# A change to a kernel

A Trainium2 kernel in Tile for eight cores. Each change is traced through the code before it is run; then its result is given, and at the end why.

## The inputs

From the reference program:

~~~python
kernel_name = 'mk_conv_preact_d2_conv_nchw512_2547f3'
~~~

The reference program's inputs, by name, type and shape, before any split over the cores:

~~~text
x: bfloat16 [4, 512, 64, 64]
L0_conv_norm_g: bfloat16 [512]
L0_conv_norm_b: bfloat16 [512]
L0_conv_in_proj_w: bfloat16 [512, 128]
L0_conv_conv_w: bfloat16 [256, 4]
L0_conv_conv_b: bfloat16 [256]
L0_conv_x_proj_w: bfloat16 [40, 256]
L0_conv_dt_proj_w: bfloat16 [256, 8]
L0_conv_dt_proj_b: bfloat16 [256]
L0_conv_A_log: bfloat16 [256, 16]
L0_conv_D_param: bfloat16 [256]
L0_conv_out_proj_w: bfloat16 [128, 256]
L0_conv_proj_w: bfloat16 [512, 512]
L0_conv_proj_b: bfloat16 [512]
L0_conv_skip_scale: bfloat16 [1]
L1_conv_w_qkv: bfloat16 [1536, 512]
L1_conv_b_qkv: bfloat16 [1536]
L1_conv_w_out: bfloat16 [512, 512]
L1_conv_b_out: bfloat16 [512]
~~~

## The kernel

This version passes the check below.

~~~python
import concourse.bass as bass
from concourse import mybir
F32 = mybir.dt.float32
BF = mybir.dt.bfloat16
A = mybir.AluOpType
AF = mybir.ActivationFunctionType
AX = mybir.AxisListType
GROUPS = [list(range(8))]
NB, L, BLK, NBLK, CH, NCH, CT, NS = 4, 4096, 1024, 4, 2048, 2, 256, 16
TT = BLK // 128
WAIT = 7
VMUL = (1, 4, 6)
EXPSET = "natural_log_exp_and_others"
def input_shard_spec():
    return {}
def kernel(tc, ins, outs):
    with tc.manual_schedule(engines={mybir.EngineType.Activation, mybir.EngineType.Pool, mybir.EngineType.SP}):
        _kernel(tc, ins, outs)
def _kernel(tc, ins, outs):
    nc = tc.nc
    from contextlib import ExitStack
    with ExitStack() as es:
        wp = es.enter_context(tc.tile_pool(name="wp", bufs=1))
        sp = es.enter_context(tc.tile_pool(name="sp", bufs=1))
        pp = es.enter_context(tc.psum_pool(name="pp", bufs=1))
        _body(tc, nc, ins, outs[0], wp, sp, pp)
def _body(tc, nc, ins, out, wp, sp, pp):
    v, s, g, t, sy = nc.vector, nc.scalar, nc.gpsimd, nc.tensor, nc.sync
    xv = ins["x"][:, :, :, :].rearrange("b c h w -> b c (h w)")
    ov = out[:, :, :, :].rearrange("b c h w -> b c (h w)")
    pid = sy.partition_id()
    hoff = (pid & 1) * 128
    ooff = 128 - hoff
    def W(shape, name, dt=BF):
        return wp.tile(shape, dt, name=name)
    def S(shape, name, bufs=1, dt=BF, tag=None):
        return sp.tile(shape, dt, name=name, tag=tag or name, bufs=bufs)
    wide = [True]
    turn = [0, 0]
    RING = ("m", "hp", "la", "m", "hp", "lb")
    def bank(tag, shape=(128, 512), dt=F32):
        if wide[0]:
            turn[0] += 1
            tag = RING[turn[0] % len(RING)]
        return pp.tile(list(shape), dt, name=tag, tag=tag, bufs=1 if tag[0] == "l" else 2)
    def M():
        return bank("m")
    def MB():
        return bank("m", (128, 8, 128), BF)
    def LM(lane):
        return bank("l" + lane)
    def LMB(lane):
        return bank("l" + lane, (128, 8, 128), BF)
    def evict(dst, src, func=AF.Copy, bias=None):
        turn[1] += 1
        if wide[0] and turn[1] % 2:
            if func == AF.Relu:
                v.tensor_scalar(dst, src, 0.0, None, A.max)
            elif func == AF.Identity:
                v.tensor_scalar(dst, src, bias, None, A.add)
            else:
                v.tensor_copy(dst, src)
        elif func == AF.Identity:
            s.activation(dst, src, func, bias=bias)
        else:
            s.activation(dst, src, func)
    def tok_load(b):
        xt = S([128, 4, NCH, CT], "xt", 2)
        for k in range(NCH):
            src = xv[b].rearrange("(ck p) l -> p ck l", p=128)
            sy.dma_start(out=xt[:, :, k, :], in_=src[:, :, bass.ds(pid * CT + k * CH, CT)])
        return xt
    xts = {0: tok_load(0)}
    busy = [False]
    def exchange(stream, full, pairs, **how):
        while busy[0]:
            yield
        busy[0] = True
        with tc.collective(replica_groups=GROUPS, shared_outs=[full], sems=1, stream=stream) as cc:
            yield
            inc = 0
            for dst, src in pairs:
                inc += cc.remote_dma_broadcast_einops(dst, src, remote_sem=cc.sems[0], exact_deps=True, **how)
            cc.wait_inc(cc.sems[0], inc, acquire=[full])
        busy[0] = False
    GATHER = dict(repeat="R p f -> S p R f")
    SCATTER = dict(rearrange="R p S i -> S p R i")
    def group_stats(st6, nm, lane):
        mv = S([128, 4, 2], "mv", 2, F32)
        for ck in range(4):
            v.bn_aggr(mv[:, ck, :], st6[:, ck].rearrange("p a b -> p (a b)"))
        my = S([128, 4, 2], "my" + nm, 2, F32)
        sq = S([128, 4], "sq4", 2, F32)
        v.tensor_tensor(sq[:], mv[:, :, 0], mv[:, :, 0], A.mult)
        v.tensor_copy(my[:, :, 0], mv[:, :, 0])
        v.tensor_tensor(my[:, :, 1], sq[:], mv[:, :, 1], A.add)
        sg = S([128, 8, 8], "sg" + nm, 2, F32)
        yield from exchange(lane, sg[:], [(sg[:], my[:].rearrange("p a b -> p (a b)"))], **GATHER)
        yield WAIT
        ps = LM(lane)
        for r in range(8):
            t.matmul(ps[:, 0:8], gm[:], sg[:, r, :], start=r == 0, stop=r == 7)
        yield
        gs = S([128, 4, 2], "gs", 2, F32)
        v.tensor_copy(gs[:], ps[:, 0:8].rearrange("p (a b) -> p a b", b=2))
        ab = S([128, 2, 4], "ab" + nm, 2, F32)
        var = S([128, 4], "var4", 2, F32)
        v.tensor_tensor(var[:], gs[:, :, 0], gs[:, :, 0], A.mult)
        v.tensor_tensor(var[:], gs[:, :, 1], var[:], A.subtract)
        yield
        s.activation(var[:], var[:], AF.Ln, bias=eps5[:, 0:1])
        s.activation(ab[:, 0, :], var[:], AF.Exp, scale=-0.5)
        v.scalar_tensor_tensor(ab[:, 1, :], gs[:, :, 0], -1.0, ab[:, 0, :], A.mult, A.mult)
        yield ab
    xns, xncs = {}, {}
    def front(b):
        if b not in xts:
            xts[b] = tok_load(b)
            yield 3
        xt = xts[b]
        xt3 = xt[:].rearrange("p c k i -> p c (k i)")
        ab = None
        st6 = S([128, 4, 1, 6], "st6", 2, F32)
        for ck in range(4):
            v.bn_stats(st6[:, ck, 0, :], xt3[:, ck, :])
        for r in group_stats(st6, "x", "a"):
            if r is None or isinstance(r, int):
                yield r
            else:
                ab = r
        xf = S([128, 4, 512], "xf", tag="a4")
        for ck in range(4):
            v.tensor_scalar(xf[:, ck, :], xt3[:, ck, :], ab[:, 0, ck : ck + 1], ab[:, 1, ck : ck + 1], A.mult, A.add)
        yield
        pm = LM("a")
        for ck in range(4):
            t.matmul(pm[:], ones[:], xf[:, ck, :], start=ck == 0, stop=ck == 3)
        yield
        mb = S([128, 512], "mb")
        s.activation(mb[:], pm[:], AF.Copy)
        var = S([128, 512], "varx", 1, F32, tag="a2")
        s.activation(var[:], pm[:], AF.Square)
        pe = LM("a")
        for ck in range(4):
            sq = S([128, 512], "xsq", 2)
            v.tensor_tensor(sq[:], xf[:, ck, :], xf[:, ck, :], A.mult)
            t.matmul(pe[:], ones[:], sq[:], start=ck == 0, stop=ck == 3)
        yield
        v.tensor_tensor(var[:], pe[:], var[:], A.subtract)
        yield
        s.activation(var[:], var[:], AF.Ln, bias=eps5[:, 0:1])
        v.tensor_tensor(xf[:], xf[:], mb[:].unsqueeze(1).broadcast_to([128, 4, 512]), A.subtract)
        rs = S([128, 512], "rs", tag="mb")
        s.activation(rs[:], var[:], AF.Exp, scale=-0.5)
        yield
        v.tensor_tensor(xf[:], xf[:], rs[:].unsqueeze(1).broadcast_to([128, 4, 512]), A.mult)
        yield
        xd = S([128, 4, 2, 512], "xd", 2)
        for ck in range(4):
            v.tensor_scalar(xd[:, ck, 0, :], xf[:, ck, :], ngf[:, ck : ck + 1], nbf[:, ck : ck + 1], A.mult, A.add)
        if b == 0:
            v.tensor_copy(xd[:, :, 1, :], xd[:, :, 0, :])
        else:
            yield
            s.activation(xd[:, :, 1, :], xd[:, :, 0, :], AF.Copy)
        xns[b] = xd
        yield
        xnc = S([128, 3 + L], "xnc", 2)
        v.memset(xnc[:, 0:3], 0.0)
        dst = xnc[:, 3 : 3 + L].rearrange("p (k r i) -> p k r i", k=NCH, r=8)
        src = xd[:].rearrange("p c d (k i) -> p k (c d) i", k=NCH)
        yield from exchange("a", xnc[:], [(dst[:, k], src[:, k]) for k in range(NCH)], **SCATTER)
        xncs[b] = xnc
        yield
    front0 = front(0)
    next(front0)
    def load(shape, name, src, dt=BF):
        tl = W(shape, name, dt)
        sy.dma_start(out=tl[:], in_=src)
        return tl
    def early_load(shape, name, tag, bufs, src):
        tl = S(shape, name, bufs, tag=tag)
        sy.dma_start(out=tl[:], in_=src)
        return tl
    inw = [
        early_load([128, 128], "inw0", "ht", 3, ins["L0_conv_in_proj_w"][bass.ds(hoff, 128), :]),
        early_load([128, 128], "inw1", "ht", 3, ins["L0_conv_in_proj_w"][bass.ds(ooff, 128), :]),
        early_load([128, 128], "inwz", "ht", 3, ins["L0_conv_in_proj_w"][bass.ds(hoff + 256, 128), :]),
    ]
    offs = [hoff, ooff]
    cw = [load([128, 4], f"cw{i}", ins["L0_conv_conv_w"][bass.ds(o, 128), :]) for i, o in enumerate(offs)]
    def col(name, key, off):
        return load([128, 1], name, ins[key][bass.ds(off, 128)].unsqueeze(1))
    cb = [col(f"cb{i}", "L0_conv_conv_b", o) for i, o in enumerate(offs)]
    xp = [early_load([40, 128], f"xp{i}", "ub", 8, ins["L0_conv_x_proj_w"][:, bass.ds(o, 128)]) for i, o in enumerate(offs)]
    dtw = load([128, 8], "dtw", ins["L0_conv_dt_proj_w"][bass.ds(hoff, 128), :])
    dtb = col("dtb", "L0_conv_dt_proj_b", hoff)
    alog = load([128, 16], "alog", ins["L0_conv_A_log"][bass.ds(hoff, 128), :])
    dpar = col("dpar", "L0_conv_D_param", hoff)
    def ch4(name, key):
        return load([128, 4], name, ins[key][:].rearrange("(k p) -> p k", p=128))
    ng = ch4("ng", "L0_conv_norm_g")
    nb = ch4("nb", "L0_conv_norm_b")
    pb = ch4("pb", "L0_conv_proj_b")
    bo = ch4("bo", "L1_conv_b_out")
    bv = load([128, 4], "bv", ins["L1_conv_b_qkv"][1024:1536].rearrange("(k p) -> p k", p=128))
    skb = load([128, 1], "skb", ins["L0_conv_skip_scale"][:].unsqueeze(0).broadcast_to([128, 1]))
    bqk = W([128, 1024], "bqk")
    g.memset(bqk[:], 0.0)
    sy.dma_start(out=bqk[0:1, :], in_=ins["L1_conv_b_qkv"][0:1024].unsqueeze(0))
    opw = load([128, 256], "opw", ins["L0_conv_out_proj_w"][:, :])
    def load_rows(key, k0=0, n=4):
        src = ins[key][:, :].rearrange("(k p) c -> p k c", p=128)
        tl = S([128, n, 512], "stg", tag="jc")
        sy.dma_start(out=tl[:], in_=src[:, k0 : k0 + n, :])
        return tl
    s.preload_act_table_set(EXPSET)
    idn = W([128, 128], "idn")
    g.memset(idn[:], 1.0)
    g.affine_select(idn[:], idn[:], pattern=[[-1, 128]], compare_op=A.is_equal, fill=0.0, base=0, channel_multiplier=1)
    ones = W([128, 128], "ones")
    g.memset(ones[:], 1.0 / 512)
    e0 = W([128, 128], "e0")
    g.memset(e0[:], 0.0)
    g.memset(e0[0:1, :], 1.0)
    gm = W([128, 128], "gm", F32)
    g.memset(gm[:], 1.0 / 128)
    gmv = gm[:].rearrange("p (a b) -> p a b", b=16)
    g.affine_select(gmv, gmv, pattern=[[-16, 8], [0, 16]], compare_op=A.is_ge, fill=0.0, base=0, channel_multiplier=1)
    g.affine_select(gmv, gmv, pattern=[[16, 8], [0, 16]], compare_op=A.is_ge, fill=0.0, base=15, channel_multiplier=-1)
    eps5 = W([128, 1], "eps5", F32)
    g.memset(eps5[:], 1e-5)
    one1 = W([128, 1], "one1", F32)
    g.memset(one1[:], 1.0)
    mt = W([128, 4, 128], "mt")
    g.memset(mt[:], 0.0)
    def f32col(name, src, n=1):
        tl = W([128, n], name, F32)
        v.tensor_copy(tl[:], src[:])
        return tl
    cwf = [f32col(f"cwf{i}", cw[i], 4) for i in range(2)]
    cbf = [f32col(f"cbf{i}", cb[i]) for i in range(2)]
    dtbf = f32col("dtbf", dtb)
    ngf, nbf = f32col("ngf", ng, 4), f32col("nbf", nb, 4)
    bof, bvf = f32col("bof", bo, 4), f32col("bvf", bv, 4)
    an = W([128, 16], "an", F32)
    s.activation(an[:], alog[:], AF.Exp)
    v.tensor_scalar(an[:], an[:], -1.0, None, A.mult)
    ddiag = W([128, 128], "ddiag")
    v.tensor_scalar(ddiag[:], idn[:], dpar[:, 0:1], None, A.mult)
    sdiag = W([128, 128], "sdiag")
    v.tensor_scalar(sdiag[:], idn[:], skb[:, 0:1], None, A.mult)
    wx, wc, xpt = [], [], []
    for hf in range(2):
        ws = S([128, 4, 128], f"ws{hf}", tag="ja" if hf else "jb")
        for j in range(4):
            v.tensor_scalar(ws[:, j, :], inw[hf][:], cwf[hf][:, j : j + 1], None, A.mult)
        ps = MB()
        for j in range(4):
            t.transpose(ps[:, j, :], ws[:, j, :], idn[:])
        tl = W([128, 4, 128], f"wx{hf}")
        v.tensor_copy(tl[:], ps[:, 0:4, :])
        wx.append(tl)
    ps = MB()
    t.transpose(ps[:, 0, :], inw[2][:], idn[:])
    for hf in range(2):
        t.transpose(ps[:, 1 + hf, 0:40], xp[hf][:], idn[0:40, 0:40])
    t.transpose(ps[0:8, 3, :], dtw[:], idn[:])
    wz = W([128, 128], "wz")
    v.tensor_copy(wz[:], ps[:, 0, :])
    for hf in range(2):
        tl = W([128, 32], f"xpt{hf}")
        v.tensor_copy(tl[:], ps[:, 1 + hf, 8:40])
        xpt.append(tl)
    dtwt = W([8, 128], "dtwt")
    v.tensor_copy(dtwt[:], ps[0:8, 3, :])
    ps = M()
    for hf in range(2):
        t.matmul(ps[:, hf * 128 : hf * 128 + 128], xp[hf][0:8, :], dtwt[:], start=True, stop=True)
    for hf in range(2):
        tl = W([128, 128], f"wc{hf}")
        v.tensor_copy(tl[:], ps[:, hf * 128 : hf * 128 + 128])
        wc.append(tl)
    opt = W([128, 2, 128], "opt")
    prt = W([128, 4, 512], "prt")
    qkt = W([128, 4, 1536], "qkt")
    wot = W([128, 4, 512], "wot")
    pbias = W([128, 4], "pbias", F32)
    def weights_job():
        ps = LMB("b")
        for h in range(2):
            t.transpose(ps[:, h, :], opw[:, h * 128 : h * 128 + 128], idn[:])
        yield
        s.activation(opt[:], ps[:, 0:2, :], AF.Copy)
        def flip(dst, src, r0, o0):
            ps = LMB("b")
            for o in range(2):
                for ck in range(4):
                    t.transpose(ps[:, o * 4 + ck, :], src[:, r0 + o, ck * 128 : ck * 128 + 128], idn[:])
            yield
            s.activation(dst[:, :, o0 * 128 : o0 * 128 + 256].rearrange("p c (o f) -> p o c f", o=2), ps[:].rearrange("p (o c) f -> p o c f", o=2), AF.Copy)
        raw = S([128, 4, 512], "prraw", tag="ja")
        prw = load_rows("L0_conv_proj_w")
        for o2 in range(2):
            yield from flip(raw, prw, o2 * 2, o2 * 2)
        psb = LM("b")
        for ot in range(4):
            for ck in range(4):
                t.matmul(psb[:, ot : ot + 1], raw[:, ck, ot * 128 : ot * 128 + 128], nb[:, ck : ck + 1], start=ck == 0, stop=ck == 3)
        yield
        v.tensor_tensor(pbias[:], psb[:, 0:4], pb[:], A.add)
        gt = S([128, 4, 512], "prg", tag="jb")
        for ck in range(4):
            v.tensor_scalar(gt[:, ck, :], raw[:, ck, :], ngf[:, ck : ck + 1], None, A.mult)
        yield
        psw = LM("b")
        for ck in range(4):
            t.matmul(psw[:], ones[:], gt[:, ck, :], start=ck == 0, stop=ck == 3)
        yield
        for ck in range(4):
            v.tensor_tensor(prt[:, ck, :], gt[:, ck, :], psw[:], A.subtract)
        yield
        for o2 in range(6):
            if o2 % 2 == 0:
                qkw = load_rows("L1_conv_w_qkv", o2 * 2, 4)
            yield from flip(qkt, qkw, (o2 % 2) * 2, o2 * 2)
        wow = load_rows("L1_conv_w_out")
        wo2 = S([128, 4, 512], "wo2", tag="ja")
        for o in range(4):
            s.activation(wo2[:, o, :].rearrange("q (h d) -> q h d", h=8), wow[:, o, :].rearrange("q (d h) -> q h d", h=8), AF.Copy)
        yield
        for o2 in range(2):
            yield from flip(wot, wo2, o2 * 2, o2 * 2)
    preps = {}
    def prep(b, k):
        xnc = xncs[b]
        xc = [S([128, BLK], f"xc{i}", 2 - i) for i in range(2)]
        zs = S([128, BLK], "zs", 2)
        o = k * BLK
        def fill(lhs, rhs):
            out = []
            for q in range(2):
                ps = M()
                m = len(lhs)
                for j in range(m):
                    t.matmul(ps[:], lhs[j], rhs(j, q), start=j == 0, stop=j == m - 1)
                out.append(ps)
            return out
        def half(x, q):
            return x[:, q * 512 : q * 512 + 512]
        def conv(hf):
            return fill([wx[hf][:, j, :] for j in range(4)], lambda j, q: xnc[:, o + q * 512 + j : o + q * 512 + j + 512])
        def brows():
            out = []
            for q in range(2):
                pb_ = M()
                for hf in range(2):
                    t.matmul(pb_[0:16, :], xpt[hf][:, 0:16], half(xc[hf], q), start=hf == 0, stop=hf == 1)
                out.append(pb_)
            return out
        def bstore(ps):
            br = S([16, BLK], "br")
            for q in range(2):
                s.activation(half(br, q), ps[q][0:16, :], AF.Copy)
            bd = nc.dram_tensor(f"bd{b}_{k}", [16, BLK], BF)
            return lambda: (sy.dma_start(out=bd[:, :], in_=br[:]), bd)[1]
        early = (b, k) == (0, 0)
        ps = conv(0)
        yield
        for q in range(2):
            s.activation(half(xc[0], q), ps[q][:], AF.Silu, bias=cbf[0][:, 0:1])
        ps = conv(1)
        yield
        for q in range(2):
            s.activation(half(xc[1], q), ps[q][:], AF.Silu, bias=cbf[1][:, 0:1])
        if early:
            bd = bstore(brows())()
        ps = fill([wz[:]], lambda j, q: xnc[:, o + q * 512 + 3 : o + q * 512 + 515])
        yield
        for q in range(2):
            s.activation(half(zs, q), ps[q][:], AF.Silu)
        s.preload_act_table_set(EXPSET)
        ps = fill([wc[0][:], wc[1][:]], lambda j, q: half(xc[j], q))
        yield
        dt = S([128, BLK], "dt", 2, F32)
        dtx = S([128, BLK], "dtx", 2)
        for q in range(2):
            s.activation(half(dt, q), ps[q][:], AF.Exp, bias=dtbf[:, 0:1])
        v.tensor_scalar(dt[:], dt[:], 1e13, None, A.min)
        yield
        s.activation(dt[:], dt[:], AF.Ln, bias=one1[:, 0:1])
        for q in range(2):
            v.scalar_tensor_tensor(half(dt, q), ps[q][:], dtbf[:, 0:1], half(dt, q), A.add, A.max)
            if early:
                v.tensor_tensor(half(dtx, q), half(dt, q), half(xc[0], q), A.mult)
        yield
        if not early:
            ps = brows()
            yield
            g.tensor_tensor(dtx[:], dt[:], xc[0][:], A.mult)
            bstore_ = bstore(ps)
        ps = M()
        for j in range(TT):
            for hf in range(2):
                t.matmul(ps[:, j * 16 : j * 16 + 16], xc[hf][:, j * 128 : j * 128 + 128], xpt[hf][:, 16:32], start=hf == 0, stop=hf == 1)
        yield
        ct = S([128, NS, TT], "ct", 2)
        s.activation(ct[:], ps[:, 0 : TT * 16].rearrange("p (j n) -> p n j", n=NS), AF.Copy)
        if not early:
            bd = bstore_()
        preps[b, k] = (xc[0], zs, dt, ct, dtx, bd)
        yield
    carry = [W([128, NS], f"carry{i}") for i in range(2)]
    hts, ubs, das, dgs, hs, ys, ygs = {}, {}, {}, {}, {}, {}, {}
    steps = [(b, k, n) for b in range(NB) for k in range(NBLK) for n in range(NS)]
    def do_exp(i):
        b, k, n = steps[i]
        da = S([128, BLK], "da", 7, F32)
        s.activation(da[:], preps[b, k][2][:], AF.Exp, scale=an[:, n : n + 1])
        das[i] = da
    def do_diag(i):
        b, k, n = steps[i]
        if n % 2:
            return
        ct = preps[b, k][3]
        dg = S([128, 2, TT, 128], "dg", 3)
        g.affine_select(
            dg[:].rearrange("p c j t -> p (c j) t"),
            ct[:, n : n + 2].rearrange("p c j -> p (c j)").unsqueeze(2).broadcast_to([128, 2 * TT, 128]),
            pattern=[[0, 2 * TT], [-1, 128]], compare_op=A.is_equal, fill=0.0, base=0, channel_multiplier=1)
        dgs[i], dgs[i + 1] = dg[:, 0], dg[:, 1]
    def do_bload(i):
        b, k, n = steps[i]
        ub = ubs[i] = S([128, BLK], "ub", 8)
        sy.dma_start(out=ub[:], in_=preps[b, k][5][n : n + 1, :].broadcast_to([128, BLK]))
    def do_bmul(i):
        b, k, n = steps[i]
        (v if n % 8 in VMUL else g).tensor_tensor(ubs[i][:], ubs[i][:], preps[b, k][4][:], A.mult)
    def do_scan(i):
        b, k, n = steps[i]
        da, u = das.pop(i), ubs.pop(i)
        cr = carry[(b * NBLK + k) % 2][:, n : n + 1]
        h = hs[i] = S([128, BLK], "h", 4)
        v.tensor_tensor_scan(h[:], da[:], u[:], cr if k > 0 else 0.0, A.mult, A.add)
    def do_carry(i):
        b, k, n = steps[i]
        h = hs.pop(i)
        if k < NBLK - 1:
            g.tensor_copy(carry[(b * NBLK + k + 1) % 2][:, n : n + 1], h[:, BLK - 1 : BLK])
    def do_tr(i):
        h = hs[i]
        hp = pp.tile([128, TT, 128], BF, name="hp", tag="hp", bufs=2)
        for j in range(TT):
            t.transpose(hp[:, j, :], h[:, j * 128 : j * 128 + 128], idn[:])
        ht = hts[i] = S([128, TT, 128], "ht", 3)
        s.activation(ht[:], hp[:], AF.Copy)
    def do_y(i):
        b, k, n = steps[i]
        xc, zs = preps[b, k][0], preps[b, k][1]
        if n == 0:
            ys[b, k] = [pp.tile([128, 512], F32, name="y", tag="y", bufs=2) for _ in range(2)]
            for q in range(2):
                t.matmul(ys[b, k][q][:], ddiag[:], xc[:, q * 512 : q * 512 + 512], start=True, stop=False, skip_group_check=True)
        y = ys[b, k]
        ht, dg = hts.pop(i), dgs.pop(i)
        for j in range(TT):
            t.matmul(y[j // 4][:, (j % 4) * 128 : (j % 4) * 128 + 128], ht[:, j, :], dg[:, j, :], start=False, stop=n == NS - 1, skip_group_check=True)
        if n == NS - 1:
            if k % 2 == 0:
                ygs[b, k // 2] = S([128, CH], "yg", 1)
            yg = ygs[b, k // 2]
            for q in range(2):
                o = (k % 2) * BLK + q * 512
                v.tensor_tensor(yg[:, o : o + 512], y[q][:], zs[:, q * 512 : q * 512 + 512], A.mult)
            if k % 2 == 1:
                lanea.add(post1(b, k // 2))
    x1s, st6s = {}, {}
    stores = []
    def post1(b, k):
        ya = S([128, 8, CT], "ya", tag="a4")
        yield from exchange("a", ya[:], [(ya[:], ygs[b, k][:].rearrange("p (r i) -> p r i", r=8))], **SCATTER)
        yield WAIT
        xd, xt = xns[b], xts[b]
        if k == 0:
            x1s[b] = S([128, 4, NCH, CT], "x1", 2)
            st6s[b] = S([128, 4, NCH, 6], "st6y", 2, F32)
        x1 = x1s[b]
        ym = S([128, 4, CT], "ym", tag="a2")
        for c2 in range(2):
            ps = LM("a")
            for cc in range(2):
                c = c2 * 2 + cc
                o = ps[:, cc * CT : cc * CT + CT]
                for h in range(2):
                    t.matmul(o, opt[:, h, :], ya[:, c * 2 + h, :], start=h == 0, stop=False)
                t.matmul(o, sdiag[:], xd[:, c, 0, k * CT : k * CT + CT], start=False, stop=True)
            yield
            evict(ym[:, c2 * 2 : c2 * 2 + 2, :], ps[:].rearrange("p (a b) -> p a b", a=2))
        sq = S([128, 4, CT], "ysq", 1)
        v.tensor_tensor(sq[:], ym[:], ym[:], A.mult)
        yield
        ps = LM("a")
        for z, src in enumerate((ym, sq)):
            for c in range(4):
                t.matmul(ps[:, z * CT : z * CT + CT], ones[:], src[:, c, :], start=c == 0, stop=c == 3)
        yield
        var = S([128, CT], "vary", 1, F32)
        s.activation(var[:], ps[:, 0:CT], AF.Square)
        v.tensor_tensor(var[:], ps[:, CT : 2 * CT], var[:], A.subtract)
        yield
        s.activation(var[:], var[:], AF.Ln, bias=eps5[:, 0:1])
        s.activation(var[:], var[:], AF.Exp, scale=-0.5)
        for o2 in range(2):
            ps = LM("a")
            for oo in range(2):
                ot = o2 * 2 + oo
                for ck in range(4):
                    t.matmul(ps[:, oo * CT : oo * CT + CT], prt[:, ck, ot * 128 : ot * 128 + 128], ym[:, ck, :], start=ck == 0, stop=ck == 3)
            yield
            tm = S([128, 2, CT], "tm", 1, F32, tag="ysq")
            v.tensor_tensor(tm[:], ps[:].rearrange("p (a b) -> p a b", a=2), var[:].unsqueeze(1).broadcast_to([128, 2, CT]), A.mult)
            for oo in range(2):
                ot = o2 * 2 + oo
                v.scalar_tensor_tensor(x1[:, ot, k, :], tm[:, oo, :], pbias[:, ot : ot + 1], xt[:, ot, k, :], A.add, A.add)
                v.bn_stats(st6s[b][:, ot, k, :], x1[:, ot, k, :])
            yield
        if k == NCH - 1:
            laneb.add(post2(b))
            if b + 2 < NB:
                lanea.add(front(b + 2))
    def post2(b):
        x13 = x1s[b][:].rearrange("p c k i -> p c (k i)")
        ab = None
        for r in group_stats(st6s[b], "y", "b"):
            if r is None or isinstance(r, int):
                yield r
            else:
                ab = r
        xg = S([128, 4, 512], "xg", tag="ja")
        for ck in range(4):
            v.tensor_scalar(xg[:, ck, :], x13[:, ck, :], ab[:, 0, ck : ck + 1], ab[:, 1, ck : ck + 1], A.mult, A.add)
        yield
        qk = S([128, 4, 1024], "qk", tag="jc")
        for tt in range(4):
            for hf in range(2):
                ps = LM("b")
                for ck in range(4):
                    t.matmul(ps[:], xg[:, ck, tt * 128 : tt * 128 + 128], qkt[:, ck, hf * 512 : hf * 512 + 512], start=ck == 0, stop=False)
                t.matmul(ps[:], e0[:], bqk[:, hf * 512 : hf * 512 + 512], start=False, stop=True)
                yield
                evict(qk[:, tt, hf * 512 : hf * 512 + 512], ps[:], AF.Relu)
        ps = LM("b")
        for p in range(4):
            for tt in range(4):
                t.matmul(ps[:, p * 128 : p * 128 + 128], qk[:, tt, p * 128 : p * 128 + 128], qk[:, tt, 512 + p * 128 : 512 + p * 128 + 128], start=tt == 0, stop=tt == 3)
        yield
        kq = S([128, 4, 64], "kq", 2)
        psv = ps[:].rearrange("p (a b) -> p a b", a=4)
        evict(kq[0:64], psv[0:64, :, 0:64])
        evict(kq[64:128], psv[64:128, :, 64:128])
        kg = S([128, 8, 256], "kg", tag="jc")
        yield from exchange("b", kg[:], [(kg[:], kq[:].rearrange("p a b -> p (a b)"))], **GATHER)
        vt = S([128, 4, 512], "vt", tag="jb")
        for p in range(4):
            ps = LM("b")
            for ck in range(4):
                t.matmul(ps[:], qkt[:, ck, 1024 + p * 128 : 1024 + p * 128 + 128], xg[:, ck, :], start=ck == 0, stop=ck == 3)
            yield
            evict(vt[:, p, :], ps[:], AF.Identity, bvf[:, p : p + 1])
        yield WAIT - 4
        ps = LM("b")
        for r in range(8):
            t.matmul(ps[:, 0:256], idn[:], kg[:, r, :], start=r == 0, stop=r == 7)
        yield
        psv = ps[:, 0:256].rearrange("p (a b) -> p a b", a=4)
        n4 = S([128, 4], "n4", 2, F32)
        v.reduce_sum(n4[:], psv, axis=AX.X)
        v.tensor_scalar(n4[:], n4[:], 1e-6, None, A.add)
        v.reciprocal(n4[:], n4[:])
        for hh in range(2):
            q = slice(hh * 64, hh * 64 + 64)
            v.tensor_tensor(mt[q, :, hh * 64 : hh * 64 + 64], psv[q], n4[q].unsqueeze(2).broadcast_to([64, 4, 64]), A.mult)
        yield
        gw = S([128, 4, 512], "gw", tag="jc")
        for p in range(4):
            ps = LM("b")
            t.matmul(ps[:], mt[:, p, :], wot[:, p, :], start=True, stop=True)
            yield
            evict(gw[:, p, :], ps[:])
        fin = S([128, 4, 512], "fin", tag="ja")
        m = 4 if b == NB - 1 else 2
        def store(ob, o0, k):
            for ot in range(4 // m):
                dst = ov[b, (o0 + ot) * 128 : (o0 + ot + 1) * 128, k * CH : (k + 1) * CH].rearrange("p (r i) -> p r i", r=8)
                src = ob[:, :, :].rearrange("p r (o k i) -> p r o k i", o=4 // m, k=NCH)[:, :, ot, k, :]
                sy.dma_start(out=dst, in_=src)
        for ot in range(4):
            ps = LM("b")
            for p in range(4):
                t.matmul(ps[:], gw[:, p, ot * 128 : ot * 128 + 128], vt[:, p, :], start=p == 0, stop=False)
            t.matmul(ps[:], idn[:], x13[:, ot, :], start=False, stop=True)
            yield
            evict(fin[:, ot, :], ps[:], AF.Identity, bof[:, ot : ot + 1])
            if (ot + 1) % (4 // m) == 0:
                o0 = ot + 1 - 4 // m
                ob = nc.dram_tensor(f"ob{b}_{o0}", [128, 8, 2048 // m], BF)
                yield from exchange("o", ob[:, :, :], [(ob[:, :, :], fin[:, o0 : ot + 1, :].rearrange("p a b -> p (a b)"))], **GATHER)
                for k in range(NCH):
                    stores.append((store, ob, o0, k))
        yield
    class Lane:
        def __init__(self):
            self.gens, self.at = [], 0
        def add(self, gen):
            self.gens.append(gen)
        def advance(self, step):
            while self.gens and step >= self.at:
                try:
                    self.at = step + (next(self.gens[0]) or 1)
                    return
                except StopIteration:
                    self.gens.pop(0)
    lanea, laneb, lanep = Lane(), Lane(), Lane()
    def drain(gen):
        for _ in gen:
            pass
    drain(front0)
    drain(prep(0, 0))
    laneb.add(weights_job())
    lanea.add(front(1))
    LA, LD, LB, LU, LC = 6, 0, 7, 4, 2
    N = len(steps)
    nexp = 0
    for i in range(LB):
        do_bload(i)
    for i in range(LU):
        do_bmul(i)
    while nexp < LA:
        do_exp(nexp)
        nexp += 1
    for i in range(LD):
        do_diag(i)
    wide[0] = False
    for i in range(N + 3):
        n = 15
        if i == N:
            wide[0] = True
        if i < N:
            b, k, n = steps[i]
            if n == 0:
                if k < NBLK - 1:
                    lanep.add(prep(b, k + 1))
                elif b + 1 < NB:
                    lanep.add(prep(b + 1, 0))
            if n >= 1:
                lanep.advance(i)
        silu = n in (2, 3) and lanep.gens
        if not silu:
            lanea.advance(i)
            laneb.advance(i)
        if i < N:
            do_scan(i)
            if stores and n >= 8:
                fn, *args = stores.pop(0)
                fn(*args)
            if i + LD < N:
                do_diag(i + LD)
            if i + LU < N:
                do_bmul(i + LU)
            if i + LB < N:
                do_bload(i + LB)
        if 0 < i <= N:
            do_tr(i - 1)
        if 1 < i <= N + 1:
            do_y(i - 2)
        if LC <= i < N + LC:
            do_carry(i - LC)
        if not silu:
            for _ in range(2):
                if nexp <= min(i + LA, N - 1):
                    do_exp(nexp)
                    nexp += 1
    i = N + 100
    while lanea.gens or laneb.gens or stores:
        i += 100
        lanea.advance(i)
        laneb.advance(i)
        while stores:
            fn, *args = stores.pop(0)
            fn(*args)
~~~

## The check

Each version is built for the chip and then run in the instruction-level simulator with its race detector on. The run must end, and the outputs must be finite and agree with the reference within bounds. A version can fail by a data race, a semaphore race, a deadlock, NaN or inf, wrong values, a read of memory that it has not written, or a refusal by the build. The simulator fills memory that was never written with NaN and refuses most reads of bytes that still belong to an earlier tile. Tile gives a tile its slot at its first write; tiles of one tag take their slots in the order in which the code first writes them, while other ready work may be reordered; a deadlock over slots is found when the kernel is built.

## Change 1, to the kernel above

~~~diff
--- before.py
+++ after.py
@@ -8,7 +8,7 @@
 GROUPS = [list(range(8))]
 NB, L, BLK, NBLK, CH, NCH, CT, NS = 4, 4096, 1024, 4, 2048, 2, 256, 16
 TT = BLK // 128
-WAIT = 7
+WAIT = 6
 VMUL = (1, 4, 6)
 EXPSET = "natural_log_exp_and_others"
 def input_shard_spec():
@@ -64,8 +64,8 @@
             s.activation(dst, src, func, bias=bias)
         else:
             s.activation(dst, src, func)
-    def tok_load(b):
-        xt = S([128, 4, NCH, CT], "xt", 2)
+    def tok_load(b, tag="xt", bufs=2):
+        xt = S([128, 4, NCH, CT], "xt", bufs, tag=tag)
         for k in range(NCH):
             src = xv[b].rearrange("(ck p) l -> p ck l", p=128)
             sy.dma_start(out=xt[:, :, k, :], in_=src[:, :, bass.ds(pid * CT + k * CH, CT)])
@@ -85,53 +85,68 @@
         busy[0] = False
     GATHER = dict(repeat="R p f -> S p R f")
     SCATTER = dict(rearrange="R p S i -> S p R i")
-    def group_stats(st6, nm, lane):
-        mv = S([128, 4, 2], "mv", 2, F32)
+    def moments(my, st6):
+        mv = S([128, 4, 2], "mv", 1, F32)
         for ck in range(4):
             v.bn_aggr(mv[:, ck, :], st6[:, ck].rearrange("p a b -> p (a b)"))
-        my = S([128, 4, 2], "my" + nm, 2, F32)
-        sq = S([128, 4], "sq4", 2, F32)
+        sq = S([128, 4], "sq4", 1, F32)
         v.tensor_tensor(sq[:], mv[:, :, 0], mv[:, :, 0], A.mult)
         v.tensor_copy(my[:, :, 0], mv[:, :, 0])
         v.tensor_tensor(my[:, :, 1], sq[:], mv[:, :, 1], A.add)
-        sg = S([128, 8, 8], "sg" + nm, 2, F32)
-        yield from exchange(lane, sg[:], [(sg[:], my[:].rearrange("p a b -> p (a b)"))], **GATHER)
+    def group_affine(my, m, nm, lane):
+        sg = S([128, 8, m * 8], "sg" + nm, 1, F32)
+        yield from exchange(lane, sg[:], [(sg[:], my[:].rearrange("p m a b -> p (m a b)"))], **GATHER)
         yield WAIT
+        yield "F"
         ps = LM(lane)
         for r in range(8):
-            t.matmul(ps[:, 0:8], gm[:], sg[:, r, :], start=r == 0, stop=r == 7)
-        yield
-        gs = S([128, 4, 2], "gs", 2, F32)
-        v.tensor_copy(gs[:], ps[:, 0:8].rearrange("p (a b) -> p a b", b=2))
-        ab = S([128, 2, 4], "ab" + nm, 2, F32)
-        var = S([128, 4], "var4", 2, F32)
-        v.tensor_tensor(var[:], gs[:, :, 0], gs[:, :, 0], A.mult)
-        v.tensor_tensor(var[:], gs[:, :, 1], var[:], A.subtract)
+            t.matmul(ps[:, 0 : m * 8], gm[:], sg[:, r, :], start=r == 0, stop=r == 7)
+        yield
+        gs = S([128, m, 4, 2], "gs" + nm, 1, F32)
+        v.tensor_copy(gs[:], ps[:, 0 : m * 8].rearrange("p (m a b) -> p m a b", m=m, b=2))
+        ab = S([128, m, 2, 4], "ab" + nm, 2 if nm == "y" else 1, F32)
+        var = S([128, m, 4], "var" + nm, 1, F32)
+        v.tensor_tensor(var[:], gs[:, :, :, 0], gs[:, :, :, 0], A.mult)
+        v.tensor_tensor(var[:], gs[:, :, :, 1], var[:], A.subtract)
         yield
         s.activation(var[:], var[:], AF.Ln, bias=eps5[:, 0:1])
-        s.activation(ab[:, 0, :], var[:], AF.Exp, scale=-0.5)
-        v.scalar_tensor_tensor(ab[:, 1, :], gs[:, :, 0], -1.0, ab[:, 0, :], A.mult, A.mult)
-        yield ab
+        s.activation(ab[:, :, 0, :], var[:], AF.Exp, scale=-0.5)
+        v.scalar_tensor_tensor(ab[:, :, 1, :], gs[:, :, :, 0], -1.0, ab[:, :, 0, :], A.mult, A.mult)
+        return ab
+    def tok_stats(my, xt3):
+        st6 = S([128, 4, 1, 6], "st6", 1, F32)
+        for ck in range(4):
+            v.bn_stats(st6[:, ck, 0, :], xt3[:, ck, :])
+        moments(my, st6)
+    abx = {}
+    def xstats():
+        my = S([128, NB - 1, 4, 2], "my3", 1, F32)
+        for b in range(1, NB):
+            xt = tok_load(b, "a4", 1) if b > 1 else tok_load(b)
+            xts.setdefault(b, xt) if b == 1 else None
+            yield 2
+            tok_stats(my[:, b - 1], xt[:].rearrange("p c k i -> p c (k i)"))
+            yield
+        ab = yield from group_affine(my, NB - 1, "x3", "a")
+        for b in range(1, NB):
+            abx[b] = ab[:, b - 1]
     xns, xncs = {}, {}
     def front(b):
         if b not in xts:
             xts[b] = tok_load(b)
-            yield 3
+            yield 2
         xt = xts[b]
         xt3 = xt[:].rearrange("p c k i -> p c (k i)")
-        ab = None
-        st6 = S([128, 4, 1, 6], "st6", 2, F32)
-        for ck in range(4):
-            v.bn_stats(st6[:, ck, 0, :], xt3[:, ck, :])
-        for r in group_stats(st6, "x", "a"):
-            if r is None or isinstance(r, int):
-                yield r
-            else:
-                ab = r
+        if b == 0:
+            my = S([128, 1, 4, 2], "myx", 1, F32)
+            tok_stats(my[:, 0], xt3)
+            abx[0] = (yield from group_affine(my, 1, "x", "a"))[:, 0]
+        ab = abx[b]
         xf = S([128, 4, 512], "xf", tag="a4")
         for ck in range(4):
             v.tensor_scalar(xf[:, ck, :], xt3[:, ck, :], ab[:, 0, ck : ck + 1], ab[:, 1, ck : ck + 1], A.mult, A.add)
         yield
+        yield "F"
         pm = LM("a")
         for ck in range(4):
             t.matmul(pm[:], ones[:], xf[:, ck, :], start=ck == 0, stop=ck == 3)
@@ -140,9 +155,10 @@
         s.activation(mb[:], pm[:], AF.Copy)
         var = S([128, 512], "varx", 1, F32, tag="a2")
         s.activation(var[:], pm[:], AF.Square)
+        yield "F"
         pe = LM("a")
         for ck in range(4):
-            sq = S([128, 512], "xsq", 2)
+            sq = S([128, 512], "xsq", 1)
             v.tensor_tensor(sq[:], xf[:, ck, :], xf[:, ck, :], A.mult)
             t.matmul(pe[:], ones[:], sq[:], start=ck == 0, stop=ck == 3)
         yield
@@ -183,9 +199,9 @@
         sy.dma_start(out=tl[:], in_=src)
         return tl
     inw = [
-        early_load([128, 128], "inw0", "ht", 3, ins["L0_conv_in_proj_w"][bass.ds(hoff, 128), :]),
-        early_load([128, 128], "inw1", "ht", 3, ins["L0_conv_in_proj_w"][bass.ds(ooff, 128), :]),
-        early_load([128, 128], "inwz", "ht", 3, ins["L0_conv_in_proj_w"][bass.ds(hoff + 256, 128), :]),
+        early_load([128, 128], "inw0", "ht", 4, ins["L0_conv_in_proj_w"][bass.ds(hoff, 128), :]),
+        early_load([128, 128], "inw1", "ht", 4, ins["L0_conv_in_proj_w"][bass.ds(ooff, 128), :]),
+        early_load([128, 128], "inwz", "ht", 4, ins["L0_conv_in_proj_w"][bass.ds(hoff + 256, 128), :]),
     ]
     offs = [hoff, ooff]
     cw = [load([128, 4], f"cw{i}", ins["L0_conv_conv_w"][bass.ds(o, 128), :]) for i, o in enumerate(offs)]
@@ -208,7 +224,7 @@
     bqk = W([128, 1024], "bqk")
     g.memset(bqk[:], 0.0)
     sy.dma_start(out=bqk[0:1, :], in_=ins["L1_conv_b_qkv"][0:1024].unsqueeze(0))
-    opw = load([128, 256], "opw", ins["L0_conv_out_proj_w"][:, :])
+    opw = early_load([128, 256], "opw", "jb", 1, ins["L0_conv_out_proj_w"][:, :])
     def load_rows(key, k0=0, n=4):
         src = ins[key][:, :].rearrange("(k p) c -> p k c", p=128)
         tl = S([128, n, 512], "stg", tag="jc")
@@ -287,12 +303,14 @@
     wot = W([128, 4, 512], "wot")
     pbias = W([128, 4], "pbias", F32)
     def weights_job():
+        yield "F"
         ps = LMB("b")
         for h in range(2):
             t.transpose(ps[:, h, :], opw[:, h * 128 : h * 128 + 128], idn[:])
         yield
         s.activation(opt[:], ps[:, 0:2, :], AF.Copy)
         def flip(dst, src, r0, o0):
+            yield "F"
             ps = LMB("b")
             for o in range(2):
                 for ck in range(4):
@@ -303,6 +321,7 @@
         prw = load_rows("L0_conv_proj_w")
         for o2 in range(2):
             yield from flip(raw, prw, o2 * 2, o2 * 2)
+        yield "F"
         psb = LM("b")
         for ot in range(4):
             for ck in range(4):
@@ -313,6 +332,7 @@
         for ck in range(4):
             v.tensor_scalar(gt[:, ck, :], raw[:, ck, :], ngf[:, ck : ck + 1], None, A.mult)
         yield
+        yield "F"
         psw = LM("b")
         for ck in range(4):
             t.matmul(psw[:], ones[:], gt[:, ck, :], start=ck == 0, stop=ck == 3)
@@ -331,7 +351,7 @@
         yield
         for o2 in range(2):
             yield from flip(wot, wo2, o2 * 2, o2 * 2)
-    preps = {}
+    preps, bds = {}, {}
     def prep(b, k):
         xnc = xncs[b]
         xc = [S([128, BLK], f"xc{i}", 2 - i) for i in range(2)]
@@ -365,23 +385,34 @@
             bd = nc.dram_tensor(f"bd{b}_{k}", [16, BLK], BF)
             return lambda: (sy.dma_start(out=bd[:, :], in_=br[:]), bd)[1]
         early = (b, k) == (0, 0)
+        yield "F"
         ps = conv(0)
         yield
         for q in range(2):
             s.activation(half(xc[0], q), ps[q][:], AF.Silu, bias=cbf[0][:, 0:1])
+        yield "F"
         ps = conv(1)
         yield
         for q in range(2):
             s.activation(half(xc[1], q), ps[q][:], AF.Silu, bias=cbf[1][:, 0:1])
         if early:
-            bd = bstore(brows())()
+            bds[b, k] = bstore(brows())()
+        yield "F"
         ps = fill([wz[:]], lambda j, q: xnc[:, o + q * 512 + 3 : o + q * 512 + 515])
         yield
         for q in range(2):
             s.activation(half(zs, q), ps[q][:], AF.Silu)
         s.preload_act_table_set(EXPSET)
+        if not early:
+            yield "F"
+            ps = brows()
+            yield
+            store = bstore(ps)
+        yield "F"
         ps = fill([wc[0][:], wc[1][:]], lambda j, q: half(xc[j], q))
         yield
+        if not early:
+            bds[b, k] = store()
         dt = S([128, BLK], "dt", 2, F32)
         dtx = S([128, BLK], "dtx", 2)
         for q in range(2):
@@ -394,11 +425,7 @@
             if early:
                 v.tensor_tensor(half(dtx, q), half(dt, q), half(xc[0], q), A.mult)
         yield
-        if not early:
-            ps = brows()
-            yield
-            g.tensor_tensor(dtx[:], dt[:], xc[0][:], A.mult)
-            bstore_ = bstore(ps)
+        yield "F"
         ps = M()
         for j in range(TT):
             for hf in range(2):
@@ -407,8 +434,8 @@
         ct = S([128, NS, TT], "ct", 2)
         s.activation(ct[:], ps[:, 0 : TT * 16].rearrange("p (j n) -> p n j", n=NS), AF.Copy)
         if not early:
-            bd = bstore_()
-        preps[b, k] = (xc[0], zs, dt, ct, dtx, bd)
+            g.tensor_tensor(dtx[:], dt[:], xc[0][:], A.mult)
+        preps[b, k] = (xc[0], zs, dt, ct, dtx)
         yield
     carry = [W([128, NS], f"carry{i}") for i in range(2)]
     hts, ubs, das, dgs, hs, ys, ygs = {}, {}, {}, {}, {}, {}, {}
@@ -432,7 +459,7 @@
     def do_bload(i):
         b, k, n = steps[i]
         ub = ubs[i] = S([128, BLK], "ub", 8)
-        sy.dma_start(out=ub[:], in_=preps[b, k][5][n : n + 1, :].broadcast_to([128, BLK]))
+        sy.dma_start(out=ub[:], in_=bds[b, k][n : n + 1, :].broadcast_to([128, BLK]))
     def do_bmul(i):
         b, k, n = steps[i]
         (v if n % 8 in VMUL else g).tensor_tensor(ubs[i][:], ubs[i][:], preps[b, k][4][:], A.mult)
@@ -452,7 +479,7 @@
         hp = pp.tile([128, TT, 128], BF, name="hp", tag="hp", bufs=2)
         for j in range(TT):
             t.transpose(hp[:, j, :], h[:, j * 128 : j * 128 + 128], idn[:])
-        ht = hts[i] = S([128, TT, 128], "ht", 3)
+        ht = hts[i] = S([128, TT, 128], "ht", 4)
         s.activation(ht[:], hp[:], AF.Copy)
     def do_y(i):
         b, k, n = steps[i]
@@ -487,6 +514,7 @@
         x1 = x1s[b]
         ym = S([128, 4, CT], "ym", tag="a2")
         for c2 in range(2):
+            yield "F"
             ps = LM("a")
             for cc in range(2):
                 c = c2 * 2 + cc
@@ -498,7 +526,8 @@
             evict(ym[:, c2 * 2 : c2 * 2 + 2, :], ps[:].rearrange("p (a b) -> p a b", a=2))
         sq = S([128, 4, CT], "ysq", 1)
         v.tensor_tensor(sq[:], ym[:], ym[:], A.mult)
-        yield
+        yield 2
+        yield "F"
         ps = LM("a")
         for z, src in enumerate((ym, sq)):
             for c in range(4):
@@ -507,10 +536,11 @@
         var = S([128, CT], "vary", 1, F32)
         s.activation(var[:], ps[:, 0:CT], AF.Square)
         v.tensor_tensor(var[:], ps[:, CT : 2 * CT], var[:], A.subtract)
-        yield
+        yield 2
         s.activation(var[:], var[:], AF.Ln, bias=eps5[:, 0:1])
         s.activation(var[:], var[:], AF.Exp, scale=-0.5)
         for o2 in range(2):
+            yield "F"
             ps = LM("a")
             for oo in range(2):
                 ot = o2 * 2 + oo
@@ -530,12 +560,9 @@
                 lanea.add(front(b + 2))
     def post2(b):
         x13 = x1s[b][:].rearrange("p c k i -> p c (k i)")
-        ab = None
-        for r in group_stats(st6s[b], "y", "b"):
-            if r is None or isinstance(r, int):
-                yield r
-            else:
-                ab = r
+        my = S([128, 1, 4, 2], "myy", 1, F32)
+        moments(my[:, 0], st6s[b])
+        ab = (yield from group_affine(my, 1, "y", "b"))[:, 0]
         xg = S([128, 4, 512], "xg", tag="ja")
         for ck in range(4):
             v.tensor_scalar(xg[:, ck, :], x13[:, ck, :], ab[:, 0, ck : ck + 1], ab[:, 1, ck : ck + 1], A.mult, A.add)
@@ -543,18 +570,20 @@
         qk = S([128, 4, 1024], "qk", tag="jc")
         for tt in range(4):
             for hf in range(2):
+                yield "F"
                 ps = LM("b")
                 for ck in range(4):
                     t.matmul(ps[:], xg[:, ck, tt * 128 : tt * 128 + 128], qkt[:, ck, hf * 512 : hf * 512 + 512], start=ck == 0, stop=False)
                 t.matmul(ps[:], e0[:], bqk[:, hf * 512 : hf * 512 + 512], start=False, stop=True)
                 yield
                 evict(qk[:, tt, hf * 512 : hf * 512 + 512], ps[:], AF.Relu)
+        yield "F"
         ps = LM("b")
         for p in range(4):
             for tt in range(4):
                 t.matmul(ps[:, p * 128 : p * 128 + 128], qk[:, tt, p * 128 : p * 128 + 128], qk[:, tt, 512 + p * 128 : 512 + p * 128 + 128], start=tt == 0, stop=tt == 3)
         yield
-        kq = S([128, 4, 64], "kq", 2)
+        kq = S([128, 4, 64], "kq", 1)
         psv = ps[:].rearrange("p (a b) -> p a b", a=4)
         evict(kq[0:64], psv[0:64, :, 0:64])
         evict(kq[64:128], psv[64:128, :, 64:128])
@@ -562,12 +591,14 @@
         yield from exchange("b", kg[:], [(kg[:], kq[:].rearrange("p a b -> p (a b)"))], **GATHER)
         vt = S([128, 4, 512], "vt", tag="jb")
         for p in range(4):
+            yield "F"
             ps = LM("b")
             for ck in range(4):
                 t.matmul(ps[:], qkt[:, ck, 1024 + p * 128 : 1024 + p * 128 + 128], xg[:, ck, :], start=ck == 0, stop=ck == 3)
             yield
             evict(vt[:, p, :], ps[:], AF.Identity, bvf[:, p : p + 1])
         yield WAIT - 4
+        yield "F"
         ps = LM("b")
         for r in range(8):
             t.matmul(ps[:, 0:256], idn[:], kg[:, r, :], start=r == 0, stop=r == 7)
@@ -583,6 +614,7 @@
         yield
         gw = S([128, 4, 512], "gw", tag="jc")
         for p in range(4):
+            yield "F"
             ps = LM("b")
             t.matmul(ps[:], mt[:, p, :], wot[:, p, :], start=True, stop=True)
             yield
@@ -595,6 +627,7 @@
                 src = ob[:, :, :].rearrange("p r (o k i) -> p r o k i", o=4 // m, k=NCH)[:, :, ot, k, :]
                 sy.dma_start(out=dst, in_=src)
         for ot in range(4):
+            yield "F"
             ps = LM("b")
             for p in range(4):
                 t.matmul(ps[:], gw[:, p, ot * 128 : ot * 128 + 128], vt[:, p, :], start=p == 0, stop=False)
@@ -610,16 +643,26 @@
         yield
     class Lane:
         def __init__(self):
-            self.gens, self.at = [], 0
+            self.gens, self.at, self.filling = [], 0, False
         def add(self, gen):
             self.gens.append(gen)
-        def advance(self, step):
-            while self.gens and step >= self.at:
+        def _run(self, step):
+            while self.gens:
                 try:
-                    self.at = step + (next(self.gens[0]) or 1)
-                    return
+                    got = next(self.gens[0])
                 except StopIteration:
                     self.gens.pop(0)
+                    continue
+                self.filling = got == "F"
+                self.at = step if self.filling else step + (got or 1)
+                return
+        def advance(self, step):
+            if step >= self.at and not self.filling:
+                self._run(step)
+        def fill(self, step):
+            if self.filling:
+                self.filling = False
+                self._run(step)
     lanea, laneb, lanep = Lane(), Lane(), Lane()
     def drain(gen):
         for _ in gen:
@@ -627,8 +670,9 @@
     drain(front0)
     drain(prep(0, 0))
     laneb.add(weights_job())
+    lanea.add(xstats())
     lanea.add(front(1))
-    LA, LD, LB, LU, LC = 6, 0, 7, 4, 2
+    LA, LD, LB, LU, LC = 6, 1, 7, 4, 2
     N = len(steps)
     nexp = 0
     for i in range(LB):
@@ -658,6 +702,8 @@
         if not silu:
             lanea.advance(i)
             laneb.advance(i)
+        if LC <= i < N + LC:
+            do_carry(i - LC)
         if i < N:
             do_scan(i)
             if stores and n >= 8:
@@ -672,19 +718,24 @@
         if 0 < i <= N:
             do_tr(i - 1)
         if 1 < i <= N + 1:
-            do_y(i - 2)
-        if LC <= i < N + LC:
-            do_carry(i - LC)
+            if steps[i - 2][2] != 0:
+                if steps[i - 2][2] == 1:
+                    do_y(i - 3)
+                do_y(i - 2)
         if not silu:
             for _ in range(2):
                 if nexp <= min(i + LA, N - 1):
                     do_exp(nexp)
                     nexp += 1
+        lanep.fill(i)
+        lanea.fill(i)
+        laneb.fill(i)
     i = N + 100
     while lanea.gens or laneb.gens or stores:
         i += 100
-        lanea.advance(i)
-        laneb.advance(i)
+        for lane in (lanea, laneb):
+            lane.advance(i)
+            lane.fill(i)
         while stores:
             fn, *args = stores.pop(0)
             fn(*args)
~~~

### Trace

1. Hunks in order.
- WAIT 7→6: lane pacing only.
- `tok_load` gains `tag`/`bufs`.
- `group_stats` is split into `moments` and `group_affine`; `tok_stats` takes the `bn_stats` loop out of `front`. Tags mv, sq4, sg*, gs*, ab*, var* and st6 drop to one buffer (aby keeps two).
- `xstats` is new: statistics of batches 1..3 in one exchange, with x of batches 2 and 3 staged under tag a4.
- `front` takes `abx[b]`; xsq goes to bufs 1; `yield "F"` marks are added here and in group_affine, weights_job, prep, post1 and post2.
- Tag ht goes 3→4.
- `opw` moves from its own wp tile to `early_load(..., "jb", 1, ...)`.
- In prep, brows moves earlier, dtx moves later, and `bds` replaces tuple slot 5.
- kq goes to bufs 1.
- Lane gains `fill`; LD goes 0→1; do_carry moves before do_scan; do_y of n=0 is delayed one step.

2. group_affine shapes. For m=3, `sg` is [128, 8, 24] fp32, the source flattens to 24 columns, `ps[:, 0:24]` lies in one bank, and the rearrange with m=3, b=2 gives a=4. The column order (m a b) matches on both sides. `ab[:, b - 1]` is [128,2,4], indexed as `ab[:, 0, ck : ck + 1]`. These agree.

3. xstats on tag a4. xt is 4·2·256 bf16 = 4096 bytes, the same as xf and ya. Batch 2 is loaded and reduced, then batch 3, then front(1) writes xf, all in lane a's order. Tag xt holds batches 0 and 1; front(2) loads a third only after post1(0,1) has issued its last read of xt 0. Closed.

4. Does prep still finish in time? With fill in the same step: n=1 conv(0); n=2 Silu and conv(1); n=3 Silu and z; n=4 z's Silu and brows; n=5 bstore and wc; n=6 `bds[b, k] = store()` and Exp; n=7 Ln; n=8 ct's matmuls; n=9 preps is set. do_bload needs bds at n=9 and do_exp needs preps at n=10. Both are present.

5. do_y and LD. At step i with `steps[i - 2][2] == 1`, do_tr(i-1) has made a third live ht (i-3, i-2, i-1), and there are four. For dg at n=3, pairs 0, 2 and 4 are live in three buffers; pair 4 takes the previous block's pair 14, whose last read was issued at n=1. Nothing is short.

6. Tag "vary": group_affine with nm "y" makes a `"var" + nm` tile, and post1 has a `"vary"` tile of 1024 bytes, also bufs 1. Could lane a's Square land on Activation between lane b's write and its Ln? By the step count, post1(b,1) ends at block (b+1,1) n=8 and post2(b) starts there; its var is written at (b+1,2) n=0 and read at n=1. post1(b+1,0) is added only at (b+1,2) n=1, and its Square comes many steps later. They do not interleave on this count.

7. opw in tag jb. Who else writes jb? `ws = S([128, 4, 128], f"ws{hf}", tag="ja" if hf else "jb")`: hf=0 gives ws0 the tag jb. The others are prg and vt, later. Bufs is 1, so one slot serves all.
Order of first writes: `opw = early_load(...)` issues its DMA in the load section; ws0's first `v.tensor_scalar(ws[:, j, :], inw[hf]...)` comes further down. The slot therefore goes to opw first. ws0 receives it once every access of opw has been done.
The only reads of opw are in weights_job: `t.transpose(ps[:, h, :], opw[:, h * 128 : h * 128 + 128], idn[:])`. That generator is added after `drain(front0)` and `drain(prep(0, 0))`, and its first fill is in loop step 0.

8. Can the reads be pulled ahead? Tensor and Vector are not among the manually scheduled engines, so the transposes might be scheduled before ws0. Their inputs, opw and idn, are ready early. Their output is `ps = LMB("b")`, written when `wide[0]` is False: tag lb, bufs=1. So the earlier lb tiles decide.
The bank calls while wide is True use `RING[turn % 6]` with lb at index 5.
- Setup: ws0's MB turn 1 hp; ws1's MB turn 2 la; MB turn 3 m; M turn 4 hp.
- front(0): statistics turn 5 lb; pm turn 6 m; pe turn 7 hp.
- prep(0,0): conv(0) turns 8 la and 9 m; conv(1) turns 10 hp and 11 lb; brows 12 m, 13 hp; z 14 la, 15 m; wc 16 hp, 17 lb.

Hence opw's transposes must take lb after turn 11's and turn 17's tiles, because tiles of one tag are first written in code order.

9. Following the chain:
- turn 11 is released only by conv(1)'s `s.activation(half(xc[1], q), ps[q][:], AF.Silu, ...)`.
- Activation is manually scheduled, so that Silu stands behind conv(0)'s Silu on its queue; the Trainium skill's PSUM page says the ScalarE queue is strict FIFO.
- conv(0)'s Silu needs matmuls on `wx[hf][:, j, :]` with hf=0.
- wx0 is copied from transposes of ws0.
- ws0 waits for jb, which opw holds until its transposes run.
- Those transposes wait for lb behind turns 11 and 17.

The circle closes: ws0 → opw's transposes → lb after conv(1)'s Silu → conv(0)'s Silu → wx0 → ws0. Turn 17 gives the same circle without the queue order, since wc's matmuls read xc0, which comes from conv(0). No legal reordering of Tensor or Vector opens it, since each edge is data, slot or bank order.

10. Could something release opw sooner? Its release depends on all its accessors, and weights_job reads both halves. Does jb have a second buffer anywhere? `early_load(..., "jb", 1, ...)`, ws0's default bufs=1, `prg` and `vt` all say one. In the version before, opw was `load(...)` into wp with its own tag, so ws0 found jb empty. The other early loads: inw in ht (four slots, three loads) and xp in ub (eight slots) are read in the setup, before ht and ub are rewritten. Only opw is read after its tag's next writer.

11. Remaining places. do_carry(i-2) pops h(i-2) after do_tr(i-2) at the step before. kq and xsq with one buffer are consumed before their next write in code order. In Lane, an "F" given by advance is run by fill in the same step, and the tail loop calls both.

12. Weighing: the slot cycle on jb and lb stands on every schedule, and it occurs in the setup before the main loop. Nothing found earlier refuses the kernel for another reason. The forecast is a deadlock over slots, reported when the kernel is built.

Verdict before the run: it deadlocks (chance of passing: 3 in 100).

### Result

The version deadlocked.

~~~text
concourse.bass_interp.DeadlockException: Deadlock detected!
Tile xnc_4232 (needed by I-4233, InstMemset from kernel.py::185) is waiting for a slot of tag 'xnc' (without tag= or offset=, a tile's tag is its name) of pool 'sp' (bufs=2); all of that tag's slots are held by xnc_1688, xnc_326.
Tile ws0_216 (needed by I-217, InstTensorScalarPtr from kernel.py::273) is waiting for a slot of tag 'jb' of pool 'sp' (bufs=1); all of that tag's slots are held by opw_170.
Tile xsq_305 (needed by I-306, InstTensorTensor from kernel.py::162) is waiting for a slot of tag 'xsq' (without tag= or offset=, a tile's tag is its name) of pool 'sp' (bufs=1); all of that tag's slots are held by xsq_302.
If the tiles on a line above must be live at the same time, raise bufs= for their tag or give some of them another tag.
Core 0, ins I-222, InstMatmult from kernel.py::276 deadlocked waiting for instruction I-217, InstTensorScalarPtr from kernel.py::273 to complete in instruction I-222
Core 0, ins I-223, InstMatmult from kernel.py::276 deadlocked waiting for instruction I-218, InstTensorScalarPtr from kernel.py::273 to complete in instruction I-223
Core 0, ins I-223, InstMatmult from kernel.py::276 deadlocked waiting for instruction I-222, InstMatmult from kernel.py::276 to start in instruction I-223
Core 0, ins I-224, InstMatmult from kernel.py::276 deadlocked waiting for instruction I-223, InstMatmult from kernel.py::276 to start in instruction I-224
Core 0, ins I-225, InstMatmult from kernel.py::276 deadlocked waiting for instruction I-222, InstMatmult from /
~~~

## Trying a fix

Steps 7 to 10 found this fault: ws0_216, needed by I-217 at line 273, waits for the jb slot of opw_170; I-222 waits for I-217. The message is cut. opw needs a tag that no setup tile writes; jc is first rewritten by weights_job after the reads.

~~~diff
--- before.py
+++ after.py
@@ -225,5 +225,5 @@
     g.memset(bqk[:], 0.0)
     sy.dma_start(out=bqk[0:1, :], in_=ins["L1_conv_b_qkv"][0:1024].unsqueeze(0))
-    opw = early_load([128, 256], "opw", "jb", 1, ins["L0_conv_out_proj_w"][:, :])
+    opw = early_load([128, 256], "opw", "jc", 1, ins["L0_conv_out_proj_w"][:, :])
     def load_rows(key, k0=0, n=4):
         src = ins[key][:, :].rearrange("(k p) c -> p k c", p=128)
~~~

ws0 finds jb empty, so wx0, both Silus and the lb banks can proceed. The next jc tile is prw, whose load follows opw's transposes and needs nothing later. The slot already holds 8192 bytes for qk, so opw's 512 add no space. The xsq and xnc waits appear to follow from the stalled setup. A hidden fault in the shared tag vary or the single buffers remains possible, but the step counts leave room. Chance of passing: 88 in 100.

The patched version passed the check.

The run confirms that `jc` cures the slot cycle and that no second fault stops the rest of the change in this check; it did not run on a chip. The patch keeps `opw` out of its own `wp` tile. It adds one wait: `prw`'s load now waits for `opw`'s transposes. The try says that `opw` needs a tag that no setup tile writes, which is stricter than the rule: a second buffer for `jb`, if SBUF has room, would also let `ws0` start before `opw` is read. The tag `vary`, shared by both lanes, stayed as it was and passed, but no run tested it alone.

## Why change 1 failed

Tile's slot order decides the case. The check's text gives it: tiles of one tag are first written in code order. With one buffer, each tile also waits for the last access of the one before. Before the change `opw` had its own tile in `wp`, so `ws0` found `jb` empty, and the late reads of `opw` held up nothing in the setup.

On a chip. The build stops while the instructions are being ordered, so no program exists and nothing reaches a chip.

The trace in hindsight. The forecast was right, by the real cause. Steps 7 to 9 decided it: `opw` ahead of `ws0` in `jb`, then the `lb` order that keeps `opw`'s reads late.

The recount agrees with steps 4 and 8: turns 5, 11 and 17 fall on `lb` and turn 7 on `hp`. `prep` sets `bds` at n=6 and `preps` at n=9.

Step 9 closes the circle through `lb`. The `xsq` line likely shows that `front(0)` itself also stalls: `pe` takes a third `hp` tile, behind the one that `ws0`'s transposes write. The trace did not mention this.

The patched version keeps every other line of the change and passed, so the doubts closed in steps 3 to 6 and 11 raised no objection there. No step rested on left-out lines.

To carry over. When a long-lived tile is moved onto a shared one-buffer tag, list that tag's writers in code order. Check that no access of the moved tile depends on the next writer, through data, slots or the fixed order of a manually scheduled engine. Whether the last access stands before or after that writer in the code, it is safe only if no such path leads back to the writer.
